# A change to a kernel

A Trainium2 kernel in raw Bass. Each change is traced through the code before it is run; then its result is given, and at the end why.

## The inputs

From the reference program:

~~~python
kernel_name = 'mk_seq_preln_d1_jaxref_r4_0e1c33'
~~~

The reference program's inputs, by name, type and shape:

~~~text
L0_attn_x: float32 [4, 2048, 256]
L0_attn_Wq: float32 [256, 256]
L0_attn_Wm: float32 [256, 256]
L0_attn_W1: float32 [256, 512]
L0_attn_W2: float32 [512, 256]
L0_attn_g1: float32 [256]
L0_attn_b1: float32 [256]
L0_attn_g2: float32 [256]
L0_attn_b2: float32 [256]
L0_ffn_sim_matrix: float32 [256, 8]
L0_ffn_gates: float32 [8]
L0_ffn_q_proj: float32 [8, 256, 128]
L0_ffn_k_proj: float32 [8, 256, 128]
L0_ffn_v_proj: float32 [8, 256, 128]
L0_ffn_o_proj: float32 [8, 128, 256]
~~~

## The kernel

This version passes the check below. Parts that the changes do not touch are left out, as marked.

~~~python
from contextlib import ExitStack
import concourse.bass as bass
from concourse import mybir
ALU = mybir.AluOpType
ACT = mybir.ActivationFunctionType
F32 = mybir.dt.float32
F32R = mybir.dt.float32r
AX_X = mybir.AxisListType.X
P = 128
TILES = 4
BLOCK = P * TILES
LN_EPS = 1e-5
# ... lines 13 to 44 left out
class Flag:
    def __init__(self, sem, per, ahead=0):
        self.sem, self.per, self.ahead = sem, per, ahead
    def at(self, n, k=None):
        return value((n + self.ahead) * self.per + (self.per if k is None else k))
    def grant(self, eng):
        eng.sem_inc(self.sem, self.ahead * self.per)
def settle(eng, paces):
    eng.sem_inc(paces[eng.engine])
def loop_blocks(eng, batches, per_batch, body):
    with eng.Fori(0, batches - 1, 1) as b:
        for j in range(per_batch):
            own = Affine(eng.snap(b + (j + 1)), 1, -(j + 1))
# ... lines 58 to 60 left out
class Ctx:
    def __init__(self, nc, stack, prefix):
        self.nc, self.stack, self.prefix = nc, stack, prefix
    def sb(self, name, shape, dt=F32):
        return self.stack.enter_context(self.nc.sbuf_tensor(self.prefix + name, shape, dt))
# ... lines 66 to 69 left out
    def flag(self, name, per, ahead=0):
        return Flag(self.sem(name), per, ahead)
def rows(dram, blk, width):
    return dram[bass.ds(value(blk.s * BLOCK), BLOCK), :].rearrange("(t p) c -> p t c", p=P)
def product(eng, out, pairs, begin=True, end=True):
    n = 3 * len(pairs)
    i = 0
    for (ah, al), (bh, bl) in pairs:
        for a, b in ((ah, bl), (ah, bh), (al, bh)):
            last = eng.matmul(out, a, b, start=(begin and i == 0), stop=(end and i == n - 1))
            i += 1
    return last
def stage1(nc, t, d):
    B, NB, C = d["B"], d["NB"], d["C"]
    H = 8
    with ExitStack() as st:
# ... lines 86 to 155 left out
        summed = c.flag("summed", 1, ahead=1)
# ... lines 157 to 168 left out
        paces = {e.engine: c.sem(f"pace_{k}") for k, e in enumerate((nc.sync, nc.gpsimd, nc.vector))}
        with nc.Block() as block:
            @block.sync
            def _(sp):
# ... lines 173 to 185 left out
                E, D = d["E"], d["D"]
# ... lines 187 to 227 left out
            def _(pool):
# ... lines 229 to 241 left out
                def row_scales(blk):
# ... lines 243 to 245 left out
                    pool.tensor_scalar(ve[:, p, :], mv[:, p, :, 1], LN_EPS, None, ALU.add).then_inc(pool_small.sem, 1)
                    pool.tensor_scalar(negmu[:, p, :], mv[:, p, :, 0], -1.0, None, ALU.mult).then_inc(pool_small.sem, 1)
# ... lines 248 to 251 left out
                    pool.tensor_scalar(rstd1[:, p, :], rstd[:, p, :], 1.0, None, ALU.add).then_inc(pool_small.sem, 1)
                    pool.tensor_tensor(negmur[:, p, :], negmu[:, p, :], rstd[:, p, :], ALU.mult).then_inc(pool_small.sem, 1)
# ... lines 254 to 264 left out
                pool.tensor_scalar(gates[:, 0, :], gates[:, 1, :], 1.0, None, ALU.add).then_inc(gate_pool, 1)
# ... lines 266 to 269 left out
                def body(blk):
# ... lines 271 to 276 left out
                    for raw, hi, lo in ((wqkv_raw, t["wqkv_hi"], t["wqkv_lo"]), (wo_raw, t["wo_hi"], t["wo_lo"])):
                        n = raw.shape[1] // (B * NB)
                        cols = bass.ds(value(blk.s * n), n)
                        pool.tensor_copy(hi[:, cols], raw[:, cols]).then_inc(w_split.sem, 1)
# ... lines 281 to 285 left out
                    if blk.j == 0:
                        pool.wait_ge(ks_done.sem, ks_done.at(blk.b - 1))
                        settle(pool, paces)
                        pool.tensor_copy(fsum[:, :, :], feat[:, blk.par, :, :]).then_inc(summed.sem, 1)
                    else:
                        pool.wait_ge(summed.sem, summed.at(blk.s - 1))
                        pool.tensor_tensor(fsum[:, :, :], fsum[:, :, :], feat[:, blk.par, :, :], ALU.add).then_inc(summed.sem, 1)
                loop_blocks(pool, B, NB, body)
            @block.vector
            def _(dve):
# ... lines 296 to 309 left out
                def normalise(blk):
                    p = blk.par
                    dve.wait_ge(pool_small.sem, pool_small.at(blk.s))
                    for i in range(TILES):
                        dve.tensor_scalar(h[:, p, i, :], x[:, p, i, :], mv[:, p, i, 0:1], rstd[:, p, i:i + 1],
                                          ALU.subtract, ALU.mult).then_inc(h_ready.sem, 1)
# ... lines 316 to 320 left out
                def features(blk, slot_waits=True):
                    if slot_waits:
                        dve.wait_ge(feat_out[blk.par].sem, feat_out[blk.par].at(blk.turn - 1))
                        dve.wait_ge(summed.sem, summed.at(blk.s - 2))
                    for bank in range(2):
                        dve.wait_ge(exp_ready.sem, exp_ready.at(blk.s, bank + 1))
                        dve.scalar_tensor_tensor(out=feat[:, blk.par, 2 * bank:2 * bank + 2, :],
                                                 in0=q[:, 2 * bank:2 * bank + 2, :], scalar=0.0,
                                                 in1=expneg[:, bank, :, :], op0=ALU.max, op1=ALU.add).then_inc(feat_ready.sem, 1)
# ... lines 330 to 337 left out
                dve.tensor_tensor(simsq[:, :, :], sim[:, :, :], sim[:, :, :], ALU.mult).then_inc(wq_split, 1)
# ... lines 339 to 341 left out
                for half in range(2):
                    dve.tensor_tensor(sn[:, half, :], sim[:, half, :], simn[:, 2, :], ALU.mult).then_inc(gate_dve, 1)
# ... lines 344 to 353 left out
                def body(blk):
# ... lines 355 to 364 left out
                    if blk.j == NB - 1:
                        dve.wait_ge(kv_done.sem, kv_done.at(blk.b))
                        for half in range(2):
                            dve.tensor_tensor(kvT[:, half, :], kvp[half][:, 0, half * P:(half + 1) * P], headmask[:, :],
                                              ALU.mult).then_inc(kv_masked.sem, 1)
# ... lines 370 to 378 left out
            def _(act):
                def split_high(blk):
                    for half in range(2):
                        act.wait_ge(transposed.sem, transposed.at(blk.s, half + 1))
                        act.activation(hT_hi[:, half, :], trp[half][:, :], ACT.Copy).then_inc(hi_ready.sem, 1)
                def exps(blk, slot_waits=True):
                    for bank in range(2):
# ... lines 386 to 388 left out
                        act.activation(negpart[:, bank, :, :], qp[bank][:, :, :], ACT.Relu, scale=-1.0).then_inc(neg_ready.sem, 1)
                        act.activation(q[:, 2 * bank:2 * bank + 2, :], qp[bank][:, :, :], ACT.Copy).then_inc(q_copied.sem, 1)
                        act.wait_ge(neg_ready.sem, neg_ready.at(blk.s, bank + 1))
                        act.wait_ge(q_copied.sem, q_copied.at(blk.s, bank + 1))
                        act.activation(expneg[:, bank, :, :], negpart[:, bank, :, :], ACT.Exp, scale=-1.0).then_inc(exp_ready.sem, 1)
# ... lines 394 to 401 left out
                act.activation(gates[:, 1, :], gates[:, 0, :], ACT.Exp, scale=-1.0).then_inc(gate_act, 1)
# ... lines 403 to 407 left out
                def body(blk):
# ... lines 409 to 415 left out
                    if blk.j == NB - 1:
                        act.wait_ge(fold_out.sem, fold_out.at(blk.b - 1))
                        act.wait_ge(ks_done.sem, ks_done.at(blk.b))
                        act.activation(ks_st[:, :], misc[0][:, 0:C], ACT.Copy).then_inc(ks_copied.sem, 1)
                        act.wait_ge(g_done.sem, g_done.at(blk.b))
                        act.activation(g_st_hi[:, :], misc[1][:, :], ACT.Copy).then_inc(fold_hi.sem, 1)
                        act.wait_ge(gT_done.sem, gT_done.at(blk.b))
                        act.activation(gT[:, :, :], kvp[0][:, :, :], ACT.Copy).then_inc(gT_copied.sem, 1)
                        for half, bank in enumerate((misc[0][:, :], kvp[1][:, :, :].rearrange("p a n -> p (a n)"))):
                            act.wait_ge(gw_done.sem, gw_done.at(blk.b, half + 1))
                            act.activation(gw_st_hi[:, half, :], bank, ACT.Copy).then_inc(fold_hi.sem, 1)
                loop_blocks(act, B, NB, body)
            @block.tensor
            def _(pe):
# ... lines 430 to 437 left out
                def project_q(blk):
                    for half in range(2):
                        pe.wait_ge(lo_ready.sem, lo_ready.at(blk.s, half + 1))
                    for i in range(TILES):
                        cols = slice(i * P, (i + 1) * P)
# ... lines 443 to 474 left out
                def fold(blk):
                    pe.wait_ge(summed.sem, summed.at(blk.s))
# ... lines 477 to 495 left out
def stage2(nc, t, d):
    B, NB, C, E, D = d["B"], d["NB"], d["C"], d["E"], d["D"]
    W3 = 3 * D
    CH = TILES * E
    with ExitStack() as st:
# ... lines 501 to 529 left out
        x1 = c.sb("x1", [P, 2, TILES, C])
# ... lines 531 to 537 left out
        before = c.sb("before", [P, E, E])
# ... lines 539 to 549 left out
        acc = c.sb("acc", [P, TILES, W3])
# ... lines 551 to 611 left out
        def last_of_tile(i):
            return i // 2 * 2 * E + 2 * (E - 1) + i % 2
        paces = {e.engine: c.sem(f"pace_{k}") for k, e in enumerate((nc.sync, nc.gpsimd, nc.vector))}
        with nc.Block() as block:
            @block.sync
            def _(sp):
# ... lines 618 to 639 left out
                def body(blk):
# ... lines 641 to 659 left out
                    cols = bass.ds(value(blk.s * BLOCK), BLOCK)
                    for name, src, ready in (("T_hi", qk_hi, qk_hi_ready), ("T_lo", qk_lo, qk_lo_ready)):
                        sp.wait_ge(ready.sem, ready.at(blk.s))
                        settle(sp, paces)
                        for i, w in enumerate("qk"):
                            sp.dma_start(t[w + name][:, cols], src[:, blk.par, i, :].bitcast(F32)).then_inc(qk_out[blk.par].sem, 16)
                    if nxt is not None:
                        store_front(nxt)
                def store_front(blk):
                    sp.wait_ge(x1_steps.sem, x1_steps.at(blk.s))
                    settle(sp, paces)
                    sp.dma_start(rows(t["x1"], blk, C), x1[:, blk.par, :, :]).then_inc(x1_out[blk.par].sem, 16)
# ... lines 672 to 681 left out
            def _(pool):
# ... lines 683 to 689 left out
                pool.tensor_scalar(notbefore[:, :, :], before[:, :, :], -1.0, 1.0, ALU.mult, ALU.add).then_inc(setup, 1)
                pool.wait_ge(setup_in, 64)
                pool.tensor_tensor(b12[:, :], b1b[:, :], b2b[:, :], ALU.add).then_inc(setup, 1)
                pool.wait_ge(setup, 4)
                def ksum_product(blk):
# ... lines 695 to 698 left out
                    pool.tensor_tensor(fz[:, :, :], feat[:, blk.par, :, :],
                                       ksum[:, :].unsqueeze(1).to_broadcast([P, TILES, C]), ALU.mult).then_inc(prod_ready.sem, 1)
                def normalise_feat(blk):
                    pool.wait_ge(den_ready.sem, den_ready.at(blk.s))
                    settle(pool, paces)
                    pool.tensor_scalar(den[:, 1, :], den[:, 0, :], ATTN_EPS, None, ALU.add).then_inc(z_steps.sem, 1)
# ... lines 705 to 707 left out
                    pool.tensor_tensor(fz[:, :, :].rearrange("p t (h k) -> p (t h) k", h=8),
                                       feat[:, blk.par, :, :].rearrange("p t (h k) -> p (t h) k", h=8),
                                       z[:, :].unsqueeze(2).to_broadcast([P, TILES * 8, C // 8]), ALU.mult).then_inc(fz_ready.sem, 1)
                def residual(blk):
                    pool.wait_ge(base_in[blk.par].sem, base_in[blk.par].at(blk.turn))
                    pool.wait_ge(x1_out[blk.par].sem, x1_out[blk.par].at(blk.turn - 1))
                    pool.tensor_tensor(x1[:, blk.par, :, :], base[:, blk.par, :, :],
                                       b12[:, :].unsqueeze(1).to_broadcast([P, TILES, C]), ALU.add).then_inc(res_ready.sem, 1)
                def rstds(blk, n):
                    pool.wait_ge(mv_ready.sem, mv_ready.at(blk.s, (n + 1) * TILES))
                    settle(pool, paces)
                    pool.tensor_scalar(ve[:, n, :], mv[:, n, :, 1], LN_EPS, None, ALU.add).then_inc(rstd_steps.sem, 1)
                    pool.wait_ge(rstd_steps.sem, rstd_steps.at(blk.s, 2 * n + 1))
                    pool.tensor_tensor(rstd[:, n, :], ve[:, n, :], t["minus_half"][:, 0:TILES], ALU.pow).then_inc(rstd_steps.sem, 1)
                def x1_scales(blk):
                    pool.wait_ge(rstd_steps.sem, rstd_steps.at(blk.s))
                    settle(pool, paces)
                    pool.tensor_scalar(negmu[:, :], mv[:, 2, :, 0], -1.0, None, ALU.mult).then_inc(h2_steps.sem, 1)
                    pool.wait_ge(h2_steps.sem, h2_steps.at(blk.s, 1))
                    pool.tensor_tensor(negmur[:, :], negmu[:, :], rstd[:, 2, :], ALU.mult).then_inc(h2_steps.sem, 1)
                    pool.tensor_scalar(nrm[:, 0, :], mv[:, 2, :, 1], float(C), None, ALU.mult).then_inc(rn_steps.sem, 1)
# ... lines 729 to 731 left out
                    pool.tensor_tensor(nrm[:, 2, :], nrm[:, 1, :], rstd[:, 2, :], ALU.mult).then_inc(rn_steps.sem, 1)
                    pool.wait_ge(rn_steps.sem, rn_steps.at(blk.s, 3))
                    settle(pool, paces)
# ... lines 735 to 737 left out
                def routing(blk):
# ... lines 739 to 741 left out
                    pool.tensor_tensor(expo[:, 1, :, :], expo[:, 0, :, :], mask[:, p, :, :], ALU.mult).then_inc(route_steps.sem, 1)
                    pool.wait_ge(route_steps.sem, route_steps.at(blk.s, 1))
                    pool.tensor_tensor(halves[:, :, 0:4], expo[:, 1, :, 0:4], expo[:, 1, :, 4:8], ALU.add).then_inc(route_steps.sem, 1)
                    pool.wait_ge(route_steps.sem, route_steps.at(blk.s, 2))
                    pool.tensor_tensor(halves[:, :, 4:6], halves[:, :, 0:2], halves[:, :, 2:4], ALU.add).then_inc(route_steps.sem, 1)
                    pool.wait_ge(route_steps.sem, route_steps.at(blk.s, 3))
                    pool.tensor_tensor(total[:, 0, :], halves[:, :, 4], halves[:, :, 5], ALU.add).then_inc(route_steps.sem, 1)
# ... lines 749 to 752 left out
                    pool.tensor_tensor(route[:, p, :, :], expo[:, 1, :, :],
                                       total[:, 1, :].unsqueeze(2).to_broadcast([P, TILES, E]), ALU.mult).then_inc(route_ready.sem, 1)
                def v_low(blk, i):
# ... lines 756 to 759 left out
                    pool.tensor_tensor(v_lo[:, p, i, :], acc[:, i, 2 * D:], v_hi[:, p, i, :].bitcast(F32),
# ... lines 761 to 789 left out
            def _(act):
                def f_high(blk):
                    for half in range(2):
                        act.wait_ge(f_transposed.sem, f_transposed.at(blk.s, half + 1))
                        act.activation(fT_hi[:, half, :], F[half][:, :], ACT.Copy).then_inc(f_hi.sem, 1)
# ... lines 795 to 797 left out
                def normalise_x1(blk):
                    act.wait_ge(h2_steps.sem, h2_steps.at(blk.s))
                    act.wait_ge(x1_steps.sem, x1_steps.at(blk.s))
                    for i in range(TILES):
                        act.activation(h2[:, i, :], x1[:, blk.par, i, :], ACT.Identity, scale=rstd[:, 2, i:i + 1],
                                       bias=negmur[:, i:i + 1]).then_inc(h2_ready.sem, 1)
                def h2_high(blk):
                    for half in range(2):
                        act.wait_ge(h2_transposed.sem, h2_transposed.at(blk.s, half + 1))
                        act.activation(h2T_hi[:, blk.par, half, :], F[2 + half][:, :], ACT.Copy).then_inc(h2_hi.sem, 1)
# ... lines 808 to 810 left out
                def v_high(blk, i):
                    act.wait_ge(combined.sem, combined.at(blk.s, last_of_tile(i) + 1))
                    if i == 0:
                        act.wait_ge(v_out[blk.par].sem, v_out[blk.par].at(blk.turn - 1))
                    act.activation(v_hi[:, blk.par, i, :], acc[:, i, 2 * D:], ACT.Copy).then_inc(v_hi_ready.sem, 1)
                def qk_high(blk):
                    act.wait_ge(qk_out[blk.par].sem, qk_out[blk.par].at(blk.turn - 1))
                    act.wait_ge(qk_transposed.sem, qk_transposed.at(blk.s))
                    for k in range(2):
                        act.activation(qk_hi[:, blk.par, k, :], F[2 + k][:, :], ACT.Copy).then_inc(qk_hi_ready.sem, 1)
# ... lines 821 to 845 left out
            def _(dve):
                combined.grant(dve)
                qk_lo_ready.grant(dve)
                msg = [F[2 + i // 2][:, (i % 2) * C:(i % 2 + 1) * C] for i in range(TILES)]
                mlp = [F[i // 2][:, (i % 2) * C:(i % 2 + 1) * C] for i in range(TILES)]
                def denominators(blk):
                    dve.wait_ge(prod_ready.sem, prod_ready.at(blk.s))
                    dve.tensor_reduce(den[:, 0, :], fz[:, :, :].rearrange("p t (h k) -> p (t h) k", h=8),
                                      AX_X, ALU.add).then_inc(den_ready.sem, 1)
# ... lines 855 to 858 left out
                def moments(blk, n, i):
# ... lines 860 to 865 left out
                    src = (msg[i], mlp[i], x1[:, blk.par, i, :])[n]
                    dve.bn_stats(stats[:, n, i, :], src).then_inc(st_ready.sem, 1)
                def gather(blk, n):
                    dve.wait_ge(st_ready.sem, st_ready.at(blk.s, (n + 1) * TILES))
                    settle(dve, paces)
                    for i in range(TILES):
                        dve.bn_aggr(mv[:, n, i, :], stats[:, n, i, :]).then_inc(mv_ready.sem, 1)
                def centre(blk, n, i):
                    dve.wait_ge(mv_ready.sem, mv_ready.at(blk.s, n * TILES + i + 1))
                    dve.scalar_tensor_tensor(out=u[:, i, :], in0=(msg, mlp)[n][i], scalar=mv[:, n, i, 0:1],
                                             in1=(g1b, g2b)[n][:, :], op0=ALU.subtract, op1=ALU.mult).then_inc(u_ready.sem, 1)
                def add_norm(blk, n, i):
# ... lines 878 to 883 left out
                    dve.scalar_tensor_tensor(out=x1[:, blk.par, i, :], in0=u[:, i, :], scalar=rstd[:, n, i:i + 1],
                                             in1=x1[:, blk.par, i, :], op0=ALU.mult, op1=ALU.add).then_inc(x1_steps.sem, 1)
# ... lines 886 to 893 left out
                def logits(blk):
                    dve.wait_ge(rn_steps.sem, rn_steps.at(blk.s))
                    for bank in range(2):
                        dve.wait_ge(lg_done.sem, lg_done.at(blk.s, bank + 1))
                        dve.tensor_tensor(lg[:, 2 * bank:2 * bank + 2, :],
                                          F[bank][:, :].rearrange("p (t n) -> p t n", t=2)[:, :, 0:E],
                                          rnorm[:, 2 * bank:2 * bank + 2].unsqueeze(2).to_broadcast([P, 2, E]),
                                          ALU.mult).then_inc(lg_ready.sem, 1)
                def router(blk, part):
# ... lines 903 to 920 left out
                    if part == 1:
                        dve.wait_ge(pair_steps.sem, pair_steps.at(blk.s, 2))
                        dve.tensor_tensor(pairs(atleast), pairs(atleast), order(before), ALU.mult).then_inc(pair_steps.sem, 1)
                        dve.tensor_tensor(pairs(above), pairs(above), order(notbefore), ALU.mult).then_inc(pair_steps.sem, 1)
                        dve.tensor_reduce(top[:, 0, :], logit[:, :, :], AX_X, ALU.max).then_inc(top_steps.sem, 1)
                    if part == 2:
                        dve.wait_ge(pair_steps.sem, pair_steps.at(blk.s, 4))
                        dve.tensor_tensor(pairs(above), pairs(above), pairs(atleast), ALU.add).then_inc(pair_steps.sem, 1)
# ... lines 929 to 932 left out
                        dve.tensor_reduce(rank[:, :, :], above[:, :, :, :], AX_X, ALU.add).then_inc(gate_steps.sem, 1)
                    if part == 3:
# ... lines 935 to 939 left out
                        step(3, dve.scalar_tensor_tensor(out=fallback[:, :, :], in0=rank[:, :, :], scalar=2.0,
                                                         in1=per_tile(top[:, 1, :]), op0=ALU.is_lt, op1=ALU.mult))
                        dve.scalar_tensor_tensor(out=mask[:, p, :, :], in0=logit[:, :, :], scalar=0.0, in1=fallback[:, :, :],
                                                 op0=ALU.is_gt, op1=ALU.max).then_inc(mask_ready.sem, 1)
                def combine(blk, k):
# ... lines 945 to 950 left out
                    if e == 0:
                        dve.wait_ge(v_lo_ready.sem, v_lo_ready.at(blk.s - 1, i + 1))
                        dve.tensor_scalar(acc[:, i, :], X[k % 4][:, :], m, None, ALU.mult).then_inc(combined.sem, 1)
                    else:
                        dve.wait_ge(combined.sem, combined.at(blk.s, k - 1))
                        dve.scalar_tensor_tensor(out=acc[:, i, :], in0=X[k % 4][:, :], scalar=m, in1=acc[:, i, :],
                                                 op0=ALU.mult, op1=ALU.add).then_inc(combined.sem, 1)
# ... lines 958 to 962 left out
                def two(what, blk, n, k):
                    what(blk, n, 2 * k)
                    what(blk, n, 2 * k + 1)
# ... lines 966 to 1020 left out
            def _(pe):
                qk_transposed.grant(pe)
# ... lines 1023 to 1033 left out
                def message(blk):
                    pe.wait_ge(f_lo.sem, f_lo.at(blk.s))
                    pe.wait_ge(fold_in.sem, fold_in.at(blk.b))
                    for i in range(TILES):
                        cols = slice(i * P, (i + 1) * P)
                        last = product(pe, F[2 + i // 2][:, (i % 2) * C:(i % 2 + 1) * C],
                                       [(split(fT_hi, fT_lo, hf, cols), split(g_hi, g_lo, hf)) for hf in range(2)])
                        if i % 2:
                            last.then_inc(msg_done.sem, 1)
                def hidden(blk, k):
                    if k >= 2:
                        pe.wait_ge(h_lo.sem, h_lo.at(blk.s, k - 1))
                    cols = slice(k * P, (k + 1) * P)
                    product(pe, F[k % 2][:, :], [(split(gw_hi, gw_lo, hf, cols), split(fT_hi, fT_lo, hf)) for hf in range(2)])\
                        .then_inc(hid_done.sem, 1)
                def mlp(blk, bank):
                    pe.wait_ge(h_lo.sem, h_lo.at(blk.s))
                    for i in (2 * bank, 2 * bank + 1):
                        cols = slice(i * P, (i + 1) * P)
                        last = product(pe, F[bank][:, (i % 2) * C:(i % 2 + 1) * C],
                                       [(split(hid_hi, hid_lo, k, cols), split(t["w2_hi"], t["w2_lo"], k)) for k in range(4)])
# ... lines 1055 to 1061 left out
                def gate(blk):
                    pe.wait_ge(h2_lo.sem, h2_lo.at(blk.s))
                    for i in range(TILES):
                        cols = slice(i * P, (i + 1) * P)
                        last = product(pe, F[i // 2][:, (i % 2) * C:(i % 2 + 1) * C],
                                       [(split(h2T_hi, h2T_lo, blk.par, hf, cols), split(t["sn_hi"], t["sn_lo"], hf)) for hf in range(2)])
                        if i % 2:
                            last.then_inc(lg_done.sem, 1)
                def expert(blk, k):
                    i, e = tile_expert(k)
                    pe.wait_ge(combined.sem, combined.at(blk.s, k - 3))
                    cols = slice(i * P, (i + 1) * P)
                    pairs = []
                    for hf in range(2):
                        w = slice((hf * E + e) * W3, (hf * E + e + 1) * W3)
                        pairs.append((split(h2T_hi, h2T_lo, blk.par, hf, cols), (t["wqkv_hi"][:, w], t["wqkv_lo"][:, w])))
                    product(pe, X[k % 4][:, :], pairs).then_inc(expert_done.sem, 1)
                def qk_transpose(blk):
                    for i in range(TILES):
                        pe.wait_ge(combined.sem, combined.at(blk.s, last_of_tile(i) + 1))
                        for k in range(2):
                            last = pe.transpose(F[2 + k][:, i * P:(i + 1) * P], acc[:, i, k * D:(k + 1) * D], ident[:, :])
# ... lines 1084 to 1112 left out
class Tally:
    def __init__(self, sem, counts, ahead=0):
        self.sem, self.counts, self.ahead = sem, counts, ahead
    def at(self, blk, k=None):
        within = sum(self.counts[:blk.j]) + (self.counts[blk.j] if k is None else k)
        return value((blk.b + self.ahead) * sum(self.counts) + within)
    def grant(self, eng):
        eng.sem_inc(self.sem, self.ahead * sum(self.counts))
def stage3(nc, t, d):
    B, NB, C, E, D = d["B"], d["NB"], d["C"], d["E"], d["D"]
    SCALE = float(D) ** -0.5
    counts = [TILES * (NB - j) for j in range(NB)]
    GROUPS = E * C // BLOCK
    OUTS = TILES * GROUPS
# ... lines 1127 to 1130 left out
    def events(blk, nxt):
        n = counts[blk.j]
        own = [("T", 0)]
        for u in range(n):
# ... lines 1135 to 1146 stand in the diff
        assert k == m
        return out
    with ExitStack() as st:
        c = Ctx(nc, st, "c_")
# ... lines 1151 to 1156 left out
        x1 = c.sb("x1", [P, 2, TILES, C])
        route = c.sb("route", [P, 2, TILES, E])
        weight = c.sb("weight", [P, 2, TILES, E])
# ... lines 1160 to 1163 left out
        nmax = c.sb("nmax", [P, TILES])
        csum = c.sb("csum", [P, 2, TILES, NB])
        rsum = c.sb("rsum", [P, 2, TILES])
        pT_hi = c.sb("pT_hi", [P, 2, BLOCK], F32R)
# ... lines 1168 to 1173 stand in the diff
        setup = c.sem("setup")
        k_in = [c.flag(f"k_in{i}", 32) for i in range(NB)]
        v_in = [c.flag(f"v_in{i}", 32) for i in range(NB)]
        q_in = [c.flag(f"q_in{i}", 32) for i in range(2)]
        x1_in = [c.flag(f"x1_in{i}", 32) for i in range(2)]
        def tally(name, ahead=0):
            return Tally(c.sem(name), counts, ahead)
# ... lines 1181 to 1189 left out
        pv_done = tally("pv_done", 1)
        rsum_ready = c.flag("rsum_ready", 1)
        rinv_ready = c.flag("rinv_ready", 1)
        weight_ready = c.flag("weight_ready", 1)
# ... lines 1194 to 1202 stand in the diff
            def _(sp):
                for g in stored:
                    g.grant(sp)
                def load_k(b, ch):
                    cols = bass.ds(value((b * NB + ch) * BLOCK), BLOCK)
                    sp.dma_start(kT_hi[:, ch, :].bitcast(F32), t["kT_hi"][:, cols]).then_inc(k_in[ch].sem, 16)
                    sp.dma_start(kT_lo[:, ch, :].bitcast(F32), t["kT_lo"][:, cols]).then_inc(k_in[ch].sem, 16)
# ... lines 1210 to 1213 left out
                def load_q(blk):
                    cols = bass.ds(value(place(blk).s * BLOCK), BLOCK)
                    sp.dma_start(qT_hi[:, blk.par, :].bitcast(F32), t["qT_hi"][:, cols]).then_inc(q_in[blk.par].sem, 16)
                    sp.dma_start(qT_lo[:, blk.par, :].bitcast(F32), t["qT_lo"][:, cols]).then_inc(q_in[blk.par].sem, 16)
                def load_x1(blk):
                    sp.wait_ge(stored[blk.par].sem, stored[blk.par].at(blk.turn - 1))
                    settle(sp, paces)
                    sp.dma_start(x1[:, blk.par, :, :], rows(t["x1"], place(blk), C)).then_inc(x1_in[blk.par].sem, 16)
# ... lines 1222 to 1229 left out
                def body(blk):
# ... lines 1231 to 1233 left out
                    if more:
                        sp.wait_ge(s_done.sem, s_done.at(blk))
                        settle(sp, paces)
                        load_k(blk.b + 1, ch)
                    if after is not None:
                        sp.wait_ge(s_done.sem, s_done.at(blk))
                        settle(sp, paces)
                        load_q(after)
                    if nxt is not None:
                        load_x1(nxt)
                    if more:
                        sp.wait_ge(pv_done.sem, pv_done.at(blk))
                        settle(sp, paces)
# ... lines 1247 to 1252 stand in the diff
                    sp.wait_ge(g.sem, g.at(B * NB // 2 - 1))
                    settle(sp, paces)
            @block.gpsimd
            def _(pool):
                pool.memset(causal[:, :], 0.0).then_inc(setup, 1)
# ... lines 1258 to 1263 stand in the diff
                    pool.tensor_tensor(rsum[:, 1, :], rsum[:, 0, :], t["minus_one"][:, 0:TILES], ALU.pow).then_inc(rinv_ready.sem, 1)
                    pool.wait_ge(rinv_ready.sem, rinv_ready.at(blk.s))
                    pool.wait_ge(x1_in[p].sem, x1_in[p].at(blk.turn))
# ... lines 1267 to 1276 stand in the diff
                    width = (i + 1) * P if ch == n - 1 else BLOCK
                    if k % n == 0:
                        act.wait_ge(nmax_ready.sem, nmax_ready.at(blk.s, i + 1))
                    if k == 0 and not (isinstance(blk.s, int) and blk.s < 2):
                        act.wait_ge(p_transposed.sem, p_transposed.at(blk.plus(-2)))
                    act.activation(probs[:, blk.par, i, ch * BLOCK:ch * BLOCK + width], S[k % 4][:, 0:width], ACT.Exp,
                                   bias=nmax[:, i:i + 1], scale=SCALE,
                                   accum_out=csum[:, blk.par, i, ch:ch + 1]).then_inc(exp_done.sem, 1)
                def scores(blk, k):
                    if k >= chunks(blk):
                        exponentials(blk, k - chunks(blk))
# ... lines 1288 to 1293 stand in the diff
                    nxt = blk.plus(1)
# ... lines 1295 to 1300 stand in the diff
                            act.wait_ge(pv_done.sem, pv_done.at(blk, k - 1))
                            act.activation(pT_hi[:, k % 2, lo:], T[k % 2][:, lo:], ACT.Copy).then_inc(p_hi.sem, 1)
                        if what == "V" and k == counts[blk.j] - 1:
                            act.wait_ge(pv_done.sem, pv_done.at(blk))
                            act.activation(oT_hi[:, :], Y[0][:, :], ACT.Copy).then_inc(o_hi.sem, 1)
                loop_blocks(act, B, NB, body)
            @block.vector
            def _(dve):
                p_lo.grant(dve)
                summed.grant(dve)
                def scores(blk, k):
                    n = chunks(blk)
                    i, ch = k // n, n - 1 - k % n
                    width = (i + 1) * P if ch == n - 1 else BLOCK
                    dve.wait_ge(s_done.sem, s_done.at(blk, k + 1))
                    if ch == n - 1:
                        dve.tensor_tensor(S[k % 4][:, i * P:(i + 1) * P], S[k % 4][:, i * P:(i + 1) * P], causal[:, :],
                                          ALU.add).then_inc(causal_done.sem, 1)
                        dve.wait_ge(causal_done.sem, causal_done.at(blk.s, i + 1))
                    dve.tensor_reduce(cmax[:, i, ch:ch + 1], S[k % 4][:, 0:width], AX_X, ALU.max).then_inc(cmax_ready.sem, 1)
                    if ch == 0:
                        dve.wait_ge(cmax_ready.sem, cmax_ready.at(blk, k + 1))
                        dve.tensor_reduce(tmax[:, i:i + 1], cmax[:, i, 0:n], AX_X, ALU.max).then_inc(tmax_ready.sem, 1)
                        dve.wait_ge(tmax_ready.sem, tmax_ready.at(blk.s, i + 1))
                        if not (isinstance(blk.s, int) and blk.s == 0):
                            dve.wait_ge(exp_done.sem, exp_done.at(blk, (i - 3) * n if i < 3 else 0))
                        dve.tensor_scalar(nmax[:, i:i + 1], tmax[:, i:i + 1], -SCALE, None, ALU.mult).then_inc(nmax_ready.sem, 1)
                def row_sums(blk):
# ... lines 1329 to 1345 stand in the diff
                def body(blk):
                    nxt = blk.plus(1)
                    row_sums(blk)
                    for what, k in events(blk, nxt):
                        if what == "S":
                            scores(nxt, k)
                        if what == "T":
                            lo = max(0, k - (counts[blk.j] - TILES)) * P
                            dve.wait_ge(p_hi.sem, p_hi.at(blk, k + 1))
                            dve.tensor_tensor(pT_lo[:, k % 2, lo:], T[k % 2][:, lo:], pT_hi[:, k % 2, lo:].bitcast(F32),
                                              ALU.subtract).then_inc(p_lo.sem, 1)
# ... lines 1357 to 1363 stand in the diff
            def _(pe):
                p_transposed.grant(pe)
                pv_done.grant(pe)
                out_done.grant(pe)
                ident = t["ident"]
                def scores(blk, k):
                    n = chunks(blk)
                    i, ch = k // n, n - 1 - k % n
                    width = max(2 * P, (i + 1) * P) if ch == n - 1 else BLOCK
                    if k == 0:
                        pe.wait_ge(q_in[blk.par].sem, q_in[blk.par].at(blk.turn))
                    if i == 0:
                        pe.wait_ge(k_in[ch].sem, k_in[ch].at(blk.b))
                    pe.wait_ge(exp_done.sem, exp_done.at(blk, k - 3))
                    cols = slice(i * P, (i + 1) * P)
                    product(pe, S[k % 4][:, 0:width],
                            [((qT_hi[:, blk.par, cols], qT_lo[:, blk.par, cols]),
                              (kT_hi[:, ch, 0:width], kT_lo[:, ch, 0:width]))]).then_inc(s_done.sem, 1)
                def transpose(blk, u):
# ... lines 1383 to 1388 stand in the diff
                    last.then_inc(p_transposed.sem, 1)
                def values(blk, u):
                    lo = max(0, u - (counts[blk.j] - TILES)) * P
# ... lines 1392 to 1417 stand in the diff
def build(nc, A, out, upto=3):
    d = dims()
    N, C = d["B"] * d["NB"] * BLOCK, d["C"]
    def scratch(name, shape):
        return nc.dram_tensor(name, shape, F32, kind="Internal").ap()
    with ExitStack() as st:
        c = Ctx(nc, st, "")
        t = dict(x2d=A["x"].rearrange("b l c -> (b l) c"), out2d=out.rearrange("b l c -> (b l) c"), **A)
        for name, cols in (("feat", C), ("base", C), ("x1", C)):
            t[name] = scratch("s_" + name, [N, C])
        for name, cols in (("ks", C), ("g_hi", 2 * C), ("g_lo", 2 * C), ("gw_hi", 4 * C), ("gw_lo", 4 * C)):
            t[name] = scratch("s_" + name, [d["B"] * P, cols])
# ... lines 1430 to 1439 left out
        t["wo_hi"] = c.sb("wo_hi", [P, d["E"] * C], F32R)
        t["wo_lo"] = c.sb("wo_lo", [P, d["E"] * C], F32R)
# ... lines 1442 to 1471 left out
~~~

## The check

Each version is built for the chip and then run in the instruction-level simulator with its race detector on. The run must end, and the outputs must be finite and agree with the reference within bounds. A version can fail by a data race, a semaphore race, a deadlock, NaN or inf, wrong values, a read of memory that it has not written, or a refusal by the build. The simulator fills memory that was never written with NaN and refuses most reads of bytes that still belong to an earlier tile.

## Change 1, to the kernel above

~~~diff
--- before.py
+++ after.py
@@ -1135,12 +1135,19 @@
             if u + 1 < n:
                 own.append(("T", u + 1))
             own.append(("V", u))
+        values_end = len(own)
         own += [("O", r) for r in range(OUTS)]
         m = counts[nxt.j] if nxt is not None else 0
-        span = len(own) - 6
+        share = max(1, m * values_end // (values_end + OUTS)) - 1
+        places = [2] + [3 + (x + 1) * (values_end - 4) // (share + 1) for x in range(share)]
+        rest = m - len(places)
+        at_o = min(2, rest)
+        places += [values_end] * at_o
+        rest -= at_o
+        places += [values_end + 2 + (OUTS - 5) * x // max(1, rest) for x in range(rest)]
         out, k = [], 0
         for at, e in enumerate(own):
-            while k < m and at >= 3 + k * (span - 3) // m:
+            while k < m and at >= places[k]:
                 out.append(("S", k))
                 k += 1
             out.append(e)
@@ -1168,6 +1175,7 @@
         pT_lo = c.sb("pT_lo", [P, 2, BLOCK], F32R)
         oT_hi = c.sb("oT_hi", [P, BLOCK], F32R)
         oT_lo = c.sb("oT_lo", [P, BLOCK], F32R)
+        term = c.sb("term", [P, 4, C])
         S = [c.ps(f"S{i}", [P, BLOCK]) for i in range(4)]
         T = [c.ps(f"T{i}", [P, BLOCK]) for i in range(2)]
         Y = [c.ps(f"Y{i}", [P, BLOCK]) for i in range(2)]
@@ -1194,9 +1202,14 @@
         o_hi = c.flag("o_hi", 1)
         o_lo = c.flag("o_lo", 1)
         out_done = c.flag("out_done", OUTS, ahead=1)
-        summed = c.flag("summed", 2 * OUTS, ahead=1)
+        summed = c.flag("summed", OUTS, ahead=1)
+        scaled = c.flag("scaled", OUTS, ahead=1)
+        added = c.flag("added", OUTS, ahead=1)
         stored = [c.flag(f"stored{i}", 16, ahead=1) for i in range(2)]
         first = Blk(0, 0, B, NB)
+        OUT_BANKS = [Y[1], T[0], T[1], Y[0]]
+        def tile_group(r):
+            return r // (2 * GROUPS) * 2 + r % 2, r % (2 * GROUPS) // 2
         paces = {e.engine: c.sem(f"pace_{k}") for k, e in enumerate((nc.sync, nc.gpsimd, nc.vector))}
         with nc.Block() as block:
             @block.sync
@@ -1247,6 +1260,8 @@
                         load_v(blk.b + 1, ch)
                     sp.wait_ge(summed.sem, summed.at(blk.s))
                     settle(sp, paces)
+                    sp.wait_ge(added.sem, added.at(blk.s))
+                    settle(sp, paces)
                     sp.dma_start(rows(t["out2d"], place(blk), C), x1[:, blk.par, :, :]).then_inc(stored[blk.par].sem, 16)
                 loop_blocks(sp, B, NB, body)
                 for g in stored:
@@ -1258,6 +1273,7 @@
                 pool.wait_ge(setup, 1)
                 pool.affine_select(out=causal[:, :], in_=causal[:, :], compare_op=ALU.is_ge, fill=MASKED, base=0,
                                    pattern=[[-1, P]], channel_multiplier=1).then_inc(setup, 1)
+                added.grant(pool)
                 def body(blk):
                     p = blk.par
                     pool.wait_ge(rsum_ready.sem, rsum_ready.at(blk.s))
@@ -1267,10 +1283,16 @@
                     pool.wait_ge(summed.sem, summed.at(blk.s - 1))
                     pool.tensor_tensor(weight[:, p, :, :], route[:, p, :, :],
                                        rsum[:, 1, :].unsqueeze(2).to_broadcast([P, TILES, E]), ALU.mult).then_inc(weight_ready.sem, 1)
+                    for q in range(OUTS):
+                        i = tile_group(q // 2 * 2 + 1)[0]
+                        pool.wait_ge(scaled.sem, scaled.at(blk.s, q + 1))
+                        pool.wait_ge(added.sem, added.at(blk.s, q))
+                        pool.tensor_tensor(x1[:, p, i, :], x1[:, p, i, :], term[:, q % 4, :], ALU.add).then_inc(added.sem, 1)
                 loop_blocks(pool, B, NB, body)
             @block.scalar
             def _(act):
                 exp_done.grant(act)
+                scaled.grant(act)
                 def exponentials(blk, k):
                     n = chunks(blk)
                     i, ch = k // n, n - 1 - k % n
@@ -1288,6 +1310,16 @@
                     if k == counts[blk.j] - 1:
                         for last in range(counts[blk.j] - chunks(blk), counts[blk.j]):
                             exponentials(blk, last)
+                def project(blk, r):
+                    i, g = tile_group(r)
+                    act.wait_ge(out_done.sem, out_done.at(blk.s, r + 1))
+                    if r == 1:
+                        act.wait_ge(weight_ready.sem, weight_ready.at(blk.s))
+                    for e in range(2):
+                        q = r - 1 + e
+                        act.wait_ge(added.sem, added.at(blk.s, q - 3))
+                        act.activation(term[:, q % 4, :], OUT_BANKS[r % 4][:, e * C:(e + 1) * C], ACT.Copy,
+                                       scale=weight[:, blk.par, i, 2 * g + e:2 * g + e + 1]).then_inc(scaled.sem, 1)
                 for k in range(counts[0]):
                     scores(first, k)
                 def body(blk):
@@ -1295,6 +1327,8 @@
                     for what, k in events(blk, nxt):
                         if what == "S":
                             scores(nxt, k)
+                        if what == "O" and k % 2 == 1:
+                            project(blk, k)
                         if what == "T":
                             lo = max(0, k - (counts[blk.j] - TILES)) * P
                             act.wait_ge(p_transposed.sem, p_transposed.at(blk, k + 1))
@@ -1329,17 +1363,16 @@
                     dve.wait_ge(exp_done.sem, exp_done.at(blk))
                     dve.tensor_reduce(rsum[:, 0, :], csum[:, blk.par, :, 0:chunks(blk)], AX_X, ALU.add).then_inc(rsum_ready.sem, 1)
                 def project(blk, r):
-                    i, g = r // GROUPS, r % GROUPS
+                    i, g = tile_group(r)
                     dve.wait_ge(out_done.sem, out_done.at(blk.s, r + 1))
                     if r == 0:
                         dve.wait_ge(weight_ready.sem, weight_ready.at(blk.s))
                     acc = x1[:, blk.par, i, :]
                     for e in range(2):
-                        if g or e:
-                            dve.wait_ge(summed.sem, summed.at(blk.s, 2 * r + e))
-                        dve.scalar_tensor_tensor(out=acc, in0=Y[(r + 1) % 2][:, e * C:(e + 1) * C],
-                                                 scalar=weight[:, blk.par, i, 2 * g + e:2 * g + e + 1], in1=acc,
-                                                 op0=ALU.mult, op1=ALU.add).then_inc(summed.sem, 1)
+                        dve.wait_ge(summed.sem, summed.at(blk.s, r + e))
+                        dve.scalar_tensor_tensor(out=acc, in0=OUT_BANKS[r % 4][:, e * C:(e + 1) * C],
+                                                 scalar=weight[:, blk.par, i, 2 * g + e:2 * g + e + 1],
+                                                 in1=acc, op0=ALU.mult, op1=ALU.add).then_inc(summed.sem, 1)
                 dve.wait_ge(setup, 2)
                 for k in range(counts[0]):
                     scores(first, k)
@@ -1357,7 +1390,7 @@
                         if what == "V" and k == counts[blk.j] - 1:
                             dve.wait_ge(o_hi.sem, o_hi.at(blk.s))
                             dve.tensor_tensor(oT_lo[:, :], Y[0][:, :], oT_hi[:, :].bitcast(F32), ALU.subtract).then_inc(o_lo.sem, 1)
-                        if what == "O":
+                        if what == "O" and k % 2 == 0:
                             project(blk, k)
                 loop_blocks(dve, B, NB, body)
             @block.tensor
@@ -1383,6 +1416,9 @@
                     first_tile = max(0, u - (counts[blk.j] - TILES))
                     if u == 0:
                         pe.wait_ge(exp_done.sem, exp_done.at(blk))
+                        pe.wait_ge(scaled.sem, scaled.at(blk.s - 1, OUTS - 2))
+                    if u == 1:
+                        pe.wait_ge(summed.sem, summed.at(blk.s - 1))
                     pe.wait_ge(p_lo.sem, p_lo.at(blk, u - 1))
                     for i in range(first_tile, TILES):
                         last = pe.transpose(T[u % 2][:, i * P:(i + 1) * P], probs[:, blk.par, i, u * P:(u + 1) * P], ident[:, :])
@@ -1392,26 +1428,35 @@
                     if u % TILES == 0:
                         pe.wait_ge(v_in[u // TILES].sem, v_in[u // TILES].at(blk.b))
                     if u == 0:
-                        pe.wait_ge(summed.sem, summed.at(blk.s - 1))
+                        pe.wait_ge(scaled.sem, scaled.at(blk.s - 1))
                     pe.wait_ge(p_lo.sem, p_lo.at(blk, u + 1))
                     product(pe, Y[0][:, lo:], [((v_hi[:, u, :], v_lo[:, u, :]), (pT_hi[:, u % 2, lo:], pT_lo[:, u % 2, lo:]))],
                             begin=(u == 0), end=(u == counts[blk.j] - 1)).then_inc(pv_done.sem, 1)
                 def project(blk, r):
-                    i, g = r // GROUPS, r % GROUPS
+                    i, g = tile_group(r)
                     if r == 0:
                         pe.wait_ge(o_lo.sem, o_lo.at(blk.s))
-                    pe.wait_ge(summed.sem, summed.at(blk.s, 2 * (r - 1)))
+                    if r >= 4 and r % 2 == 0:
+                        pe.wait_ge(summed.sem, summed.at(blk.s, r - 2))
+                    if r >= 4 and r % 2 == 1:
+                        pe.wait_ge(scaled.sem, scaled.at(blk.s, r - 3))
                     w = slice(g * BLOCK, (g + 1) * BLOCK)
                     cols = slice(i * P, (i + 1) * P)
-                    product(pe, Y[(r + 1) % 2][:, :], [((oT_hi[:, cols], oT_lo[:, cols]), (t["wo_hi"][:, w], t["wo_lo"][:, w]))])\
+                    product(pe, OUT_BANKS[r % 4][:, :], [((oT_hi[:, cols], oT_lo[:, cols]), (t["wo_hi"][:, w], t["wo_lo"][:, w]))])\
                         .then_inc(out_done.sem, 1)
                 for k in range(counts[0]):
                     scores(first, k)
                 def body(blk):
                     nxt = blk.plus(1)
                     for what, k in events(blk, nxt):
-                        {"S": lambda: scores(nxt, k), "T": lambda: transpose(blk, k), "V": lambda: values(blk, k),
-                         "O": lambda: project(blk, k)}[what]()
+                        if what == "S":
+                            scores(nxt, k)
+                        if what == "T":
+                            transpose(blk, k)
+                        if what == "V":
+                            values(blk, k)
+                        if what == "O":
+                            project(blk, k)
                 loop_blocks(pe, B, NB, body)
 def dims():
     return dict(B=4, NB=4, C=256, E=8, D=128, WCOLS=2 * 8 * 384 + 8 * 256)
~~~

### Trace

1. Hunks in order.
- `events`: the S events of the next block move to `places`, and `values_end` is new.
- New SBUF tile `term` [128, 4, 256] fp32.
- `summed` goes from 32 to 16 per block. `scaled` and `added` are new, 16 per block with ahead=1. `OUT_BANKS` = Y1, T0, T1, Y0. `tile_group` is new.
- sync: the store also waits `added`.
- gpsimd: `added.grant`, then 16 adds of `term` into `x1`.
- scalar: `scaled.grant`, then a `project` for odd r.
- vector: `project` for even r only.
- tensor: transposes wait `scaled`/`summed`, `values` waits `scaled`, `project` gets new banks and waits, and the lambda dict becomes ifs.

2. Constants: C=256, E=8, BLOCK=512, so GROUPS=4 and OUTS=16. `counts` is [16, 12, 8, 4]. `tile_group` gives r=0 (0,0), r=1 (1,0), r=2 (0,1), r=7 (1,3), r=8 (2,0), r=15 (3,3). All 16 pairs occur once. Even r covers tiles 0 and 2, odd r tiles 1 and 3. The weight column 2g+e reaches 7 at most, inside E=8.

3. Does `events` place every S? `values_end` = 2n.
- n=16, m=12: share 7; places 2, 6, 10, 13, 17, 20, 24, 27, 32, 32, 34, 39. That is 12, and 39 < 48.
- n=12, m=8: 2, 8, 13, 18, 24, 24, 26, 31, with 40 own events.
- n=8, m=4: 2, 9, 16, 16.
- n=4, m=16: 2, 3, 4, 5, 6, 8, 8, 10, 11, 12, 13, 14, 16, 17, 18, 19, with 24 own events.
- m=0: places is [2], rest is -1, `[values_end] * -1` is empty, and `k < m` is false before any indexing.

The lists are monotonic and have length m, so `assert k == m` holds.

4. Bank by bank, r writes OUT_BANKS[r % 4]. Is r=0 on Y1 free? The last reader is vector r=12 of the previous block. The tensor queue passed `summed.at(blk.s - 1)` at u == 1, and n is at least 4, so that transpose always exists. r=1 and r=2 take T0 and T1: the last `values` waited `p_lo.at(blk, u + 1)`, the vector read that follows the scalar one through `p_hi`. r=3 takes Y0: `o_lo` at r == 0 follows `o_hi`, so both readers have finished.

5. Reuse within the block. r=4 on Y1 waits summed 2, and vector r=0 gives 2. r=6 on T1 waits 4, given by r=0 and r=2. r=5 on T0 waits scaled 2, given by r=1. r=7 on Y0 waits 4. At the end, r=14 waits summed 12 (r=0 to 10 give 12) and r=15 waits scaled 12 (r=1 to 11 give 12). Each wait covers the bank's own last reader. No bank has two reading engines during projection, so the collision the Trainium skill describes for two engines on one bank and quadrant needs an overlap that these waits exclude.

6. Across blocks: u == 0 writes T0, last read by scalar r=13, whose terms are q=12 and 13, so count 14. The code waits `scaled.at(blk.s - 1, OUTS - 2)` = 14. u == 1 writes T1, last read by vector r=14; full `summed` covers it. `values` at u == 0 writes Y0, last read by scalar r=15; full `scaled` covers it. The `summed` wait removed there has moved to an earlier instruction on the same queue.

7. Initial values: ahead=1 gives grants of 16 for each of the three flags, by the engine that later increments it (`summed.grant(dve)`, `scaled.grant(act)`, `added.grant(pool)`). At s=0 the waits are 14, 16 and, for q=0, `added.at(0, -3)` = 13. All are met by the grant. Per block, vector makes 8·2 = 16 increments, scalar 16, pool 16. Counts match, and each semaphore has a single incrementing engine.

8. `term` slots: q=0 of block s writes slot 0, last read by pool q=12 of s-1. The wait is (s+1)·16 - 3, which is 13 adds of the previous block. q=4 waits 1, q=15 waits 12. Pool reads slot q % 4 after `scaled.at(blk.s, q + 1)`. Every slot is written before its first read.

9. Could x1 race? Vector writes tiles 0 and 2; pool writes `tile_group(q // 2 * 2 + 1)[0]`, which is 1 for q=0..7 and 3 for q=8..15. Pool chains its own read-modify-writes by `added.at(blk.s, q)`, vector by `summed.at(blk.s, r + e)`: r=0 waits 0 and 1, r=2 waits 2 and 3. The load is ordered by pool's `x1_in` wait, and vector gets it through `weight_ready`. The store waits both sums, and the reload waits `stored`.

10. Is `weight[:, p]` overwritten under the scalar reader? Its readers two blocks earlier finished before pool passed `scaled` 16 of that block. Vector readers are covered by `summed.at(blk.s - 1)`. For the new readers, scalar r == 1 waits `weight_ready` before its first read.

11. Does the moved S order break score buffers? `nmax` for a next block with n=4 after one with n=1 waits only (i-3)·4, less than needed by itself. `row_sums(blk)` waits `exp_done.at(blk)` in full at the start of the vector body, which closes that. S banks still wait `exp_done.at(blk, k - 3)`.

12. Deadlock: take the event position as a clock. Tensor S_k needs exponential k-4, which scalar issues at S event k or earlier, from scores k-4. Scalar O waits `out_done` of the same event and pool adds of earlier terms. Pool waits `rsum_ready` from the start of the vector body, `x1_in` loaded in the previous sync body, and `summed` of the previous block. The sync wait on `added` needs only this block's projections. Every edge goes back, or from tensor to a reader at the same event, so no cycle appears.

13. Legality: pool touches only SBUF `x1` and `term`. Scalar reads PSUM and writes SBUF; its scale is a [128, 1] fp32 SBUF operand, which the Trainium skill allows for ACTIVATE. Whether the builder treats Copy specially on this point is not printed; the activation tables page mentions Copy operand handling without a refusal. Vector has one PSUM and one SBUF tensor input.

14. Space: `term` adds 4 KiB. Several declarations are left out, so the total cannot be formed exactly; the visible large tiles plus the probable size of `probs` leave some room below 208 KiB. PSUM stays at eight banks.

15. Weighing: no fault was found. The riskiest new access is tensor reusing T0 at u == 0 while scalar still scales r=13, closed by `scaled.at(blk.s - 1, OUTS - 2)`. The residual doubts are the Copy activation with a pointer scale and unseen space. The forecast is a pass.

Verdict before the run: it passes the check (chance of passing: 85 in 100).

### Result

The version passed the check.

## Why change 1 passed

A near version failed with a data race:

~~~text
PsumBankConflict: PSUM bank conflict (core 0): Activation READ(c_Y1) and the earlier DVE READ(c_Y1) both use PSUM bank 7, partitions 0-31, and nothing orders them: the earlier instruction is DVE instruction #1923 and engine Activation is only synchronized with DVE instructions through #1920.
[cut]
~~~

From that version to this one (the hunks that bear on the fault; 4 others are left out):

~~~diff
--- before.py
+++ after.py
@@ -1206,14 +1205,10 @@
         summed = c.flag("summed", OUTS, ahead=1)
         scaled = c.flag("scaled", OUTS, ahead=1)
-        added = c.flag("added", OUTS - TILES, ahead=1)
-        finished = c.flag("finished", TILES, ahead=1)
+        added = c.flag("added", OUTS, ahead=1)
         stored = [c.flag(f"stored{i}", 16, ahead=1) for i in range(2)]
         first = Blk(0, 0, B, NB)
+        OUT_BANKS = [Y[1], T[0], T[1], Y[0]]
         def tile_group(r):
             return r // (2 * GROUPS) * 2 + r % 2, r % (2 * GROUPS) // 2
-        def last_of_tile(i):
-            return i // 2 * 2 * GROUPS + 2 * (GROUPS - 1) + i % 2
-        def term_of(r):
-            return sum(tile_group(other)[1] > 0 for other in range(r))
         paces = {e.engine: c.sem(f"pace_{k}") for k, e in enumerate((nc.sync, nc.gpsimd, nc.vector))}
         with nc.Block() as block:
@@ -1323,14 +1313,12 @@
                 def project(blk, r):
                     i, g = tile_group(r)
-                    q = term_of(r)
                     act.wait_ge(out_done.sem, out_done.at(blk.s, r + 1))
-                    if r == 0:
+                    if r == 1:
                         act.wait_ge(weight_ready.sem, weight_ready.at(blk.s))
-                    if g:
+                    for e in range(2):
+                        q = r - 1 + e
                         act.wait_ge(added.sem, added.at(blk.s, q - 3))
-                    else:
-                        act.wait_ge(finished.sem, finished.at(blk.s - 1, i + 1))
-                    act.activation(term[:, q % 4, :] if g else odd[:, i, :], Y[(r + 1) % 2][:, C:], ACT.Copy,
-                                   scale=weight[:, blk.par, i, 2 * g + 1:2 * g + 2]).then_inc(scaled.sem, 1)
+                        act.activation(term[:, q % 4, :], OUT_BANKS[r % 4][:, e * C:(e + 1) * C], ACT.Copy,
+                                       scale=weight[:, blk.par, i, 2 * g + e:2 * g + e + 1]).then_inc(scaled.sem, 1)
                 for k in range(counts[0]):
                     scores(first, k)
@@ -1340,5 +1328,5 @@
                         if what == "S":
                             scores(nxt, k)
-                        if what == "O":
+                        if what == "O" and k % 2 == 1:
                             project(blk, k)
                         if what == "T":
@@ -1380,9 +1368,10 @@
                     if r == 0:
                         dve.wait_ge(weight_ready.sem, weight_ready.at(blk.s))
-                    if g:
-                        dve.wait_ge(summed.sem, summed.at(blk.s, r - 1))
                     acc = x1[:, blk.par, i, :]
-                    dve.scalar_tensor_tensor(out=acc, in0=Y[(r + 1) % 2][:, 0:C], scalar=weight[:, blk.par, i, 2 * g:2 * g + 1],
-                                             in1=acc, op0=ALU.mult, op1=ALU.add).then_inc(summed.sem, 1)
+                    for e in range(2):
+                        dve.wait_ge(summed.sem, summed.at(blk.s, r + e))
+                        dve.scalar_tensor_tensor(out=acc, in0=OUT_BANKS[r % 4][:, e * C:(e + 1) * C],
+                                                 scalar=weight[:, blk.par, i, 2 * g + e:2 * g + e + 1],
+                                                 in1=acc, op0=ALU.mult, op1=ALU.add).then_inc(summed.sem, 1)
                 dve.wait_ge(setup, 2)
                 for k in range(counts[0]):
@@ -1402,5 +1391,5 @@
                             dve.wait_ge(o_hi.sem, o_hi.at(blk.s))
                             dve.tensor_tensor(oT_lo[:, :], Y[0][:, :], oT_hi[:, :].bitcast(F32), ALU.subtract).then_inc(o_lo.sem, 1)
-                        if what == "O":
+                        if what == "O" and k % 2 == 0:
                             project(blk, k)
                 loop_blocks(dve, B, NB, body)
@@ -1428,4 +1417,7 @@
                     if u == 0:
                         pe.wait_ge(exp_done.sem, exp_done.at(blk))
+                        pe.wait_ge(scaled.sem, scaled.at(blk.s - 1, OUTS - 2))
+                    if u == 1:
+                        pe.wait_ge(summed.sem, summed.at(blk.s - 1))
                     pe.wait_ge(p_lo.sem, p_lo.at(blk, u - 1))
                     for i in range(first_tile, TILES):
@@ -1437,5 +1429,4 @@
                         pe.wait_ge(v_in[u // TILES].sem, v_in[u // TILES].at(blk.b))
                     if u == 0:
-                        pe.wait_ge(summed.sem, summed.at(blk.s - 1))
                         pe.wait_ge(scaled.sem, scaled.at(blk.s - 1))
                     pe.wait_ge(p_lo.sem, p_lo.at(blk, u + 1))
@@ -1446,9 +1437,11 @@
                     if r == 0:
                         pe.wait_ge(o_lo.sem, o_lo.at(blk.s))
-                    pe.wait_ge(summed.sem, summed.at(blk.s, r - 1))
-                    pe.wait_ge(scaled.sem, scaled.at(blk.s, r - 1))
+                    if r >= 4 and r % 2 == 0:
+                        pe.wait_ge(summed.sem, summed.at(blk.s, r - 2))
+                    if r >= 4 and r % 2 == 1:
+                        pe.wait_ge(scaled.sem, scaled.at(blk.s, r - 3))
                     w = slice(g * BLOCK, (g + 1) * BLOCK)
                     cols = slice(i * P, (i + 1) * P)
-                    product(pe, Y[(r + 1) % 2][:, :], [((oT_hi[:, cols], oT_lo[:, cols]), (t["wo_hi"][:, w], t["wo_lo"][:, w]))])\
+                    product(pe, OUT_BANKS[r % 4][:, :], [((oT_hi[:, cols], oT_lo[:, cols]), (t["wo_hi"][:, w], t["wo_lo"][:, w]))])\
                         .then_inc(out_done.sem, 1)
                 for k in range(counts[0]):
~~~

The tightest place is PSUM reading during projection, now shared by two engines. The rule, in the Trainium skill's PSUM page and enforced by the message, is that two engines may not touch one bank and quadrant at once, reads against reads included.

The near version broke it. For every r, vector read `Y[(r + 1) % 2][:, 0:C]` and scalar read `Y[(r + 1) % 2][:, C:]`: different columns, same bank. Both waited for the same `out_done` count, and none of their other printed waits orders one read after the other. The message names an Activation read and a DVE read of `c_Y1`, bank 7, unordered; likely one even r, though it names no r.

Here `if what == "O" and k % 2 == 0` (vector) and `k % 2 == 1` (scalar) split the work by r, and `OUT_BANKS = [Y[1], T[0], T[1], Y[0]]` indexed by `r % 4` gives vector Y1 and T1, scalar T0 and Y0. No bank has two projection readers.

Refills wait for the bank's own reader: `summed.at(blk.s, r - 2)` or `scaled.at(blk.s, r - 3)`. Since T banks now hold outputs, `scaled.at(blk.s - 1, OUTS - 2)` and `summed.at(blk.s - 1)` guard the next block's transposes, and `values` waits `scaled.at(blk.s - 1)` for Y0. No printed run removes these last waits (not run).

On a chip. No chip run of this version is shown, and a pass in the simulator leaves that open.

The trace in hindsight. The forecast was right. Step 5 decided it: one reading engine per projection bank, with refill counts 2, 4 and 12, which recount correctly; step 6's 14 and its full counts, which are 16, do too.

Step 12 is false in "Every edge goes back, or from tensor to a reader at the same event". With four chunks, tensor S_k waits for exponential k-4, which scalar issues in that same S event; vector also waits on scalar's `p_hi` and `o_hi` at the same event. There is still no cycle: exponential k-4 needs scores only through k-1.

Step 3's "have length m" is false for m=0, where `places` is [2]; `k < m` keeps that entry unused, so the assertion still holds.

Step 14 guessed ("probable size of `probs`") with declarations left out, and step 13 left open Copy with a pointer scale. The pass settles both for this build and simulator.

To carry over. When PSUM evacuation is shared between vector and scalar, check that each bank has one reader or an ordering wait, since disjoint columns do not help. When outputs borrow transpose banks, check that the next block's first transpose into each waits for that bank's last reader.
